# A change to a kernel

A Trainium2 kernel in raw Bass. Each change is traced through the code before it is run; then its result is given, and at the end why.

## The inputs

From the reference program:

~~~python
kernel_name = 'mk_gnn_resnorm_d4_gnn_r32_627f73'
~~~

The reference program's inputs, by name, type and shape:

~~~text
x: float32 [50000, 160]
src: int32 [25000]
dst: int32 [25000]
edge_attr_10: float32 [25000, 10]
edge_attr_16: float32 [25000, 16]
edge_attr_3: float32 [25000, 3]
edge_attr_4: float32 [25000, 4]
edge_attr_64: float32 [25000, 64]
node_vec1: float32 [50000, 1]
L0_gnn_gamma_s: float32 [64]
L0_gnn_beta_s: float32 [64]
L0_gnn_gamma_v: float32 [32]
L0_gnn_Ws_src: float32 [64, 64]
L0_gnn_Wv_src: float32 [32, 32]
L0_gnn_Ws_dst: float32 [64, 64]
L0_gnn_Wv_dst: float32 [32, 32]
L0_gnn_W_rbf: float32 [16, 224]
L0_gnn_W_alpha: float32 [96, 64]
L0_gnn_alpha_dot: float32 [1, 4, 16]
L0_gnn_Ws_val: float32 [96, 64]
L0_gnn_Wv_val: float32 [128, 32]
L0_gnn_Wg: float32 [64, 32]
L0_gnn_w2_ss: float32 [64]
L0_gnn_w2_sv: float32 [64]
L0_gnn_w2_vs: float32 [32]
L0_gnn_w2_vv0: float32 [32]
L0_gnn_w2_vv1: float32 [32]
L0_gnn_Ws_vlin: float32 [96, 64]
L0_gnn_Wv_vlin: float32 [128, 32]
L0_gnn_Wps: float32 [64, 64]
L0_gnn_Wpv: float32 [32, 32]
L1_gnn_lin1_ws: float32 [64, 64]
L1_gnn_lin1_wv: float32 [32, 32]
L1_gnn_fc_w1: float32 [64, 64]
L1_gnn_fc_w2: float32 [64, 224]
L1_gnn_sc_ws: float32 [64, 96]
L1_gnn_sc_wv: float32 [32, 32]
L1_gnn_lin2_ws: float32 [96, 96]
L1_gnn_lin2_wv: float32 [128, 32]
L2_gnn_W_si0: float32 [64, 64]
L2_gnn_W_si1: float32 [32, 32]
L2_gnn_W_l1_0: float32 [64, 64]
L2_gnn_W_l1_1: float32 [32, 32]
L2_gnn_W_l2_00: float32 [64, 64]
L2_gnn_W_l2_10: float32 [32, 64]
L2_gnn_W_l2_01: float32 [64, 32]
L2_gnn_W_l2_11: float32 [32, 32]
L2_gnn_W_fc1: float32 [10, 100]
L2_gnn_W_fc2: float32 [100, 192]
L3_gnn_W_skip0: float32 [64, 96]
L3_gnn_W_skip1: float32 [32, 32]
L3_gnn_W_nl0: float32 [64, 64]
L3_gnn_W_nl1: float32 [32, 32]
L3_gnn_W_fc1: float32 [64, 64]
L3_gnn_W_fc2: float32 [64, 224]
L3_gnn_W_out_s: float32 [96, 96]
L3_gnn_W_out_v: float32 [128, 32]
~~~

## The kernel

This version passes the check below. Parts that the changes do not touch are left out, as marked.

~~~python
from contextlib import ExitStack
import concourse.bass as bass
from concourse import mybir
F32 = mybir.dt.float32
BF16 = mybir.dt.bfloat16
I32 = mybir.dt.int32
ALU = mybir.AluOpType
ACT = mybir.ActivationFunctionType
AX = mybir.AxisListType
P = 128
N, E = 50000, 25000
S, V, H = 64, 32, 4
V3, C = 3 * V, S + 3 * V
HS, HV = S // H, V // H
Q = 4
GRP = Q * P
# ... lines 17 to 24 left out
XW = 164
TW = 192
# ... lines 27 to 32 left out
K_LAST = K_PIDX + 1
K_HALF = K_LAST + 1
KW = K_HALF + 16
def weight_plan():
    plan, at = {}, 0
# ... lines 38 to 41 left out
    for L, (hs, at_rows, hid, sw) in enumerate(((128, 32, 0, 160), (128, 64, 64, 96), (128, 10, 100, 64), (64, 64, 64, 96))):
# ... lines 43 to 70 left out
PLAN, WW = weight_plan()
def build(nc, x_in, attr_in, keys_in, w_in, wscale_in, const_in, out, stop_after=4):
    with ExitStack() as ctx:
        def sb(name, shape, dt=F32):
            return ctx.enter_context(nc.sbuf_tensor("sb_" + name, shape, dt))
        sems = {}
# ... lines 77 to 87 left out
        con = sb("con", [P, KW])
# ... lines 89 to 93 left out
        def W(name, r0=0, r1=None, c0=0, c1=None):
            rows, at, cols = PLAN[name]
            return w[r0:(rows if r1 is None else r1), at + c0:at + (cols if c1 is None else c1)]
        def col(k, rows=P):
            at = PLAN["cols"][1] + k
            return w[0:rows, at:at + 1]
        F = [ctx.enter_context(nc.psum_tensor(f"ps_f{k}", [P, 512], F32)) for k in range(4)]
        O = ctx.enter_context(nc.psum_tensor("ps_o", [P, Q, 512], F32))
        M = sb("M", [P, 2, Q, TW])
        G = sb("G", [P, 2, Q, TW])
# ... lines 104 to 111 left out
        def tmp(name, shape, dt=F32):
            return room.enter_context(nc.sbuf_tensor("sb_" + name, shape, dt))
# ... lines 114 to 138 left out
        HP = ET // 2
# ... lines 140 to 151 left out
        XG = tmp("XG", [P, 2, Q, S + C + V])
        XD = tmp("XD", [P, 2, Q, XW])
        XN = tmp("XN", [P, Q, 3 * P])
        DOT = tmp("DOT", [P, Q, 2 * V3])
        XSQ = tmp("XSQ", [P, Q, 2, C])
        STAT = tmp("STAT", [P, 2, 2, Q, 2])
        RST = tmp("RST", [P, 2, 2, Q, 2])
# ... lines 159 to 174 left out
        U = tmp("U", [P, 2, Q, V3])
# ... lines 176 to 181 left out
        LA = tmp("LA", [P, Q, S])
        SG = tmp("SG", [P, Q, V3])
# ... lines 184 to 192 left out
        TA = tmp("TA", [P, GRP])
        TV = tmp("TV", [P, GRP])
# ... lines 195 to 216 left out
        gathered = [sem("gathered0"), sem("gathered1")]
# ... lines 218 to 220 left out
        gate = sem("gate")
        ALL, CONV, CROSS, ZERO, L12 = (0, 1, 2, 3), (1, 2, 3), (0, 1, 3), (0,), (1, 2)
# ... lines 223 to 243 left out
        def on(eng, name, L, i, u, per=1, k=0):
            wait(eng, sems[name], i * (2 * per) + (base(name, L) * per + u * per + k + 1))
        def before(eng, name, L, i, u, per=1):
            wait(eng, sems[name], i * (2 * per) + (base(name, L) * per + u * per))
# ... lines 248 to 321 left out
        def prep_sync(sp):
            sp.dma_start(w[:, :], w_in).then_inc(loaded, 16)
            sp.dma_start(con[:, :], const_in).then_inc(loaded, 16)
# ... lines 325 to 340 left out
            for r, table in enumerate((by_dst, by_src)):
                key = table[:, KEY_OF[r]:KEY_OF[r] + 1]
                sp.dma_start(keys2[:, r, 1:2 * P + 1].unsqueeze(2), key[0:EP, :].rearrange("(p n) c -> p n c", p=HP), allow_slow_non_contiguous=True).then_inc(keys_in_rows, 16)
                sp.dma_start(keys2[:, r, 2 * P + 1:2 * P + 2].unsqueeze(2), key[1:EP + 1, :].rearrange("(p n) c -> p n c", p=HP)[:, 2 * P - 1:2 * P, :], allow_slow_non_contiguous=True).then_inc(keys_in_rows, 16)
                sp.wait_ge(zeroed, 2)
                sp.dma_start(keys2[1:HP, r, 0:1].unsqueeze(2), key[0:EP, :].rearrange("(p n) c -> p n c", p=HP)[0:HP - 1, 2 * P - 1:2 * P, :], allow_slow_non_contiguous=True).then_inc(keys_in_rows, 16)
            sp.wait_ge(run_step, ROW_STEPS["link"])
            sp.dma_start(new_key.rearrange("(p n) -> p n", p=HP), link2[:, :]).then_inc(links_stored, 16)
        def prep_vector(dve):
# ... lines 350 to 364 left out
            for name, c0, c1, factor in (("o2s", 0, S, 3), ("o2s", S, S + V, 6), ("o2s", S + V, 160, 3), ("o2v", 0, V3, 4), ("o2v", V3, 192, 5)):
                dve.tensor_scalar(W(name, c0=c0, c1=c1), W(name, c0=c0, c1=c1), col(factor, V3), None, ALU.mult).then_inc(setup_done["dve"], 1)
            dve.wait_ge(setup_done["pe"], 1)
            dve.tensor_copy(W("oab0", r1=S, c0=P, c1=P + V), F[0][0:S, 0:V]).then_inc(setup_done["dve"], 1)
            dve.tensor_copy(W("of0", c0=P, c1=P + V), F[0][:, V:2 * V]).then_inc(setup_done["dve"], 1)
# ... lines 370 to 394 left out
            for r in range(2):
                dve.tensor_tensor_scan(inc[:, r, :], onesj[:, :], cnt[:, r, :], 0.0, ALU.mult, ALU.add).then_inc(count_step, 1)
# ... lines 397 to 402 left out
            for r in range(2):
                dve.tensor_scalar(off[:, 1, r, :], offi[:, r, :], bcol[:, r:r + 1], None, ALU.add).then_inc(count_step, 1)
            def ranks(i, u):
# ... lines 406 to 409 left out
                dve.tensor_scalar(oht[:, u, :, :].rearrange("p r n -> p (r n)"), rows[:, 2 * P:4 * P], con[:, K_PIDX:K_PIDX + 1], None, ALU.is_equal).then_inc(c_oht, 1)
# ... lines 411 to 416 left out
            def places(i, u):
# ... lines 418 to 425 left out
                dve.tensor_tensor(pos_i[:, u, :], pos[:, u, :, 0], pos[:, u, :, 1], ALU.add).then_inc(c_posi, 1)
# ... lines 427 to 444 left out
            dve.scalar_tensor_tensor(row_to2[:, :, :], next_eq[:, :, :], BIG, here, ALU.mult, ALU.add).then_inc(run_step, 1)
# ... lines 446 to 452 left out
            dve.scalar_tensor_tensor(place4, same_tile[:, :, :].rearrange("p r (h n) -> p (r h) n", h=2), 1.0,
                                     con[0:HP, K_IOTA:K_IOTA + P].unsqueeze(1).broadcast_to([HP, 4, P]), ALU.subtract, ALU.mult).then_inc(run_step, 1)
            dve.wait_ge(run_step, ROW_STEPS["parts"])
            for r in range(2):
                dve.tensor_tensor_scan(last2[:, r, 2 * P - 1::-1], same_tile[:, r, 2 * P - 1::-1], place2[:, r, 2 * P - 1::-1],
                                       0.0, ALU.mult, ALU.add).then_inc(run_step, 1)
# ... lines 459 to 462 left out
            dve.scalar_tensor_tensor(carry4[:, :, :, P - 1:P], last4[:, :, :, 0:1], -1.0, prev4[:, :, :, 0:1], ALU.add, ALU.mult).then_inc(run_step, 1)
            dve.tensor_scalar(link2[:, :], prev_eq[:, 0, :], 1.0, -NEG, ALU.subtract, ALU.mult).then_inc(run_step, 1)
            dve.wait_ge(run_step, ROW_STEPS["link"])
            dve.tensor_scalar(carry4[:, :, :, P - 1:P], carry4[:, :, :, P - 1:P], -1.0, -1.0, ALU.mult, ALU.add).then_inc(run_step, 1)
# ... lines 467 to 473 left out
        def prep_tensor(pe):
            pe.wait_ge(setup_done["dve"], 2)
            pe.matmul(F[0][0:S, 0:V], W("vst"), W("wg"), start=True, stop=True)
            pe.matmul(F[0][:, V:2 * V], W("vst2"), W("wg"), start=True, stop=True).then_inc(setup_done["pe"], 1)
# ... lines 478 to 519 left out
            pe.sem_inc(gate, 1)
            for r in range(2):
                for h in range(2):
                    n = slice(h * P, (h + 1) * P)
                    for k, src in enumerate((last2, carry2)):
                        at = (k * 2 + h) * HP
                        pe.transpose(F[r][:, at:at + HP], src[:, r, n], ident[0:HP, 0:HP])
                    at = (r * 2 + h) * HP
# ... lines 528 to 538 left out
        def prep_pool(pool):
            def diagonals(t, u):
                wait(pool, c_row, t - 1)
                pool.sem_inc(gate, 1)
                pool.tensor_tensor(dg[:, u, :, :, :], ident.unsqueeze(1).unsqueeze(1).broadcast_to([P, 3, 2, P]),
                                   byte_f[:, :, :, bass.ds(t, 1)].broadcast_to([P, 3, 2, P]), ALU.mult).then_inc(c_dg, 1)
# ... lines 545 to 547 left out
            def scatter(i, u):
                pool.wait_ge(row_in[u], i * 16 + 16)
                pool.wait_ge(c_posi, i * 2 + (u + 1))
                pool.sem_inc(gate, 1)
# ... lines 552 to 564 left out
        def two_before(eng, name, L, i, u, per=1):
            before(eng, name, L, i, u - 1, per)
# ... lines 567 to 574 left out
        def edge_sync(sp, L):
# ... lines 576 to 579 left out
            def load(i, u):
# ... lines 581 to 587 left out
                if L == 0:
                    two_before(sp, "d_mb", L, i, u)
                    sp.dma_start(MK[:, u, 0:GRP], links[bass.ds(i * 2 + u, 1), :].broadcast_to([H, GRP])).then_inc(link_ready[u], 16)
# ... lines 591 to 598 left out
        def gathered_base(L):
            return 16 * Q * HALF * (L + 1 if L else 0)
        def edge_pool(pool, L):
            stores_before(pool, L)
            def gather(i, u):
                pool.wait_ge(row_ready[u], i * 16 + 16 * (HALF * L + 1))
                pool.sem_inc(gate, 1)
                for q in range(Q):
                    idx = A[:, u, q, OTHER[L]:OTHER[L] + 1].bitcast(I32)
                    pool.indirect_dma_start(out=XG[:, u, q, S:S + XW], out_offset=None, in_=X_OF[L],
                                            in_offset=bass.IndirectOffsetOnAxis(ap=idx, axis=0)).then_inc(gathered[u], 16)
                    if L == 0:
                        idx = A[:, u, q, KEY[L]:KEY[L] + 1].bitcast(I32)
                        pool.indirect_dma_start(out=XD[:, u, q, :], out_offset=None, in_=X_OF[L],
                                                in_offset=bass.IndirectOffsetOnAxis(ap=idx, axis=0)).then_inc(gathered[u], 16)
            def cross(i, u, k):
                on(pool, f"a_dx{k}", L, i, u)
                pool.tensor_tensor(xd(C1[:, u, :, :]), xd(DX[:, u, :, V:4 * V]), bd(ER[:, u, :, 2:5]), ALU.mult)
                pool.tensor_tensor(xd(C2[:, u, :, :]), xd(DX[:, u, :, 2 * V:5 * V]), bd(ER[:, u, :, 1:4]), ALU.mult).then_inc(sems[f"l_c{k}"], 1)
            def dot(src, dst, i, u, wait, name):
                on(pool, wait, L, i, u)
                pool.tensor_tensor(dst.rearrange("p q (d x) -> p q d x", x=3), src.rearrange("p q (d x) -> p q d x", x=3),
                                   ER[:, u, :, 0:3].unsqueeze(2).broadcast_to([P, Q, V, 3]), ALU.mult).then_inc(sems[name], 1)
            def prepare(i, u):
                if L == 0:
                    on(pool, "d_er", L, i, u)
# ... lines 625 to 634 stand in the diff
                if L == 3:
                    on(pool, "d_sq", L, i, u)
                    pool.tensor_tensor(KN[:, u, :], SM3[:, u, :, 0], con[:, K_HALF:K_HALF + Q], ALU.pow).then_inc(sems["l_rn"], 1)
                before(pool, "d_dt", L, i, u)
                dot(XG[:, u, :, 2 * S:2 * S + V3], DOT[:, :, 0:V3], i, u, "d_er", "l_dot")
# ... lines 640 to 660 stand in the diff
                    on(pool, "a_g", L, i, u)
                pool.sem_inc(gate, 1)
                for q in range(Q):
                    src = (M if L else G)[:, u, q, :]
                    pool.indirect_dma_start(out=TABLE[L], out_offset=bass.IndirectOffsetOnAxis(ap=IDX[:, u, q:q + 1], axis=0),
                                            in_=src, in_offset=None, bounds_check=NP - 1, oob_is_err=False).then_inc(scattered[u], 16)
# ... lines 667 to 673 stand in the diff
            k_at = ATR[L]
            def flip(bank, rows, src, name):
                pe.sem_inc(gate, 1)
                for q in range(Q):
                    ins = pe.transpose(bank[0:rows, q * P:(q + 1) * P], src(q), ident)
                ins.then_inc(sems[name], 1)
            def product(bank, name, lhsT, rhs):
                pe.matmul(bank[0:lhsT.shape[1], :], lhsT, rhs, start=True, stop=True).then_inc(sems[name], 1)
            def turn(i, u):
                xs = XG[:, u, :, :]
                if L == 0:
# ... lines 685 to 696 stand in the diff
                if L in L12:
                    on(pe, "l_se", L, i, u)
                before(pe, "d_p3", L, i, u)
                flip(F[0], HSK[L], (lambda q: xs[:, q, 0:P]) if L < 3 else (lambda q: xs[:, q, S:2 * S]), "p_xts")
                before(pe, "d_p5" if L != 2 else "a_v", L, i, u)
                flip(F[1], P, lambda q: xs[:, q, 2 * S:2 * S + P], "p_xtv")
                before(pe, "d_p1", L, i, u)
                flip(F[2], k_at, lambda q: A[:, u, q, ATC[L]:ATC[L] + k_at], "p_at")
            def scalars(i, u):
                if L:
                    on(pe, "a_at", L, i, u)
                    before(pe, "a_hid", L, i, u)
                    pe.sem_inc(gate, 1)
                    product(F[3], "p_hid", W(f"fc{L}"), AT[0:k_at, u, :])
                on(pe, "a_xts", L, i, u)
                product(F[0], "p_hs", W(f"hs{L}"), XTs[0:HSK[L], u, :])
            def hidden(u):
                return HID[0:HIDK[L], u, :] if L else AT[0:k_at, u, :]
            def vectors(i, u):
                on(pe, "a_xtv", L, i, u)
                if L:
                    product(F[1], "p_hv", W(f"hv{L}"), XTv[:, u, :])
                else:
                    on(pe, "a_xtd", L, i, u)
                    pe.matmul(F[1][:, :], W("hv0"), XTv[:, u, :], start=True, stop=False)
                    pe.matmul(F[1][:, :], W("hvd0"), XTd[:, :], start=False, stop=True).then_inc(sems["p_hv"], 1)
            def scalar_weights(i, u):
                on(pe, ("a_at", "d_hid", "a_hid", "a_hid")[L], L, i, u)
                product(F[2], "p_wab", W(f"wab{L}"), hidden(u))
            def vector_weights(i, u):
                on(pe, "a_s2", L, i, u)
                product(F[0], "p_w3", W(f"w34{L}"), hidden(u))
            def cross_weights(i, u):
                if L in CROSS:
                    on(pe, "a_v", L, i, u)
                    product(F[1], "p_w5", W(f"w5{L}"), hidden(u))
            def outputs(i, u):
                on(pe, "d_p3", L, i, u)
# ... lines 735 to 742 stand in the diff
                    pe.matmul(O[:, q, 0:sw + V], P1[:, u, e], W(f"oab{L}"), start=True, stop=False, skip_group_check=True)
                    pe.matmul(O[:, q, 0:sw], P3[:, u, e], W(f"of{L}"), start=False, stop=True, skip_group_check=True)
                    ins = pe.matmul(O[:, q, sw + V:sw + V + V3], P3[:, u, e], W(f"oc{L}"), start=True, stop=True, skip_group_check=True)
                    if L in CROSS:
                        ins = pe.matmul(O[:, q, sw + V + V3:sw + V + 2 * V3], P5[0:V3, u, e], W(f"od{L}"), start=True, stop=True, skip_group_check=True)
                ins.then_inc(sems["p_out"], 1)
            def sum_rows(i, u, q):
                to = O[:, q, MAT[L]:MAT[L] + MW[L]]
                pe.matmul(to, SEL[:, u, q, :], MSG[:, u, q, 0:MW[L]], start=True, stop=False, skip_group_check=True)
                if q:
                    on(pe, "a_sum", L, i, u, per=Q, k=q - 1)
                    prev = M[:, u, q - 1, 0:MW[L]]
                else:
                    prev = M[:, 1 - u, Q - 1, 0:MW[L]] if L else MPS[:, 0:MW[L]]
                pe.matmul(to, CAR[:, u, q, :], prev, start=False, stop=True, skip_group_check=True).then_inc(sems["p_sum"], 1)
# ... lines 758 to 764 left out
            def body(i, u, more, more2):
                j, v = i + u, 1 - u
                outputs(i, u)
                if more:
# ... lines 769 to 772 left out
                for q, piece in enumerate((scalars, vectors, scalar_weights, vector_weights)):
                    sum_rows(i, u, q)
                    if more:
                        piece(j, v)
                        if q == 3:
# ... lines 778 to 784 stand in the diff
                    vectors(j, v)
                    on(pe, "a_at", 0, j, v)
                on(pe, "d_ae", 0, i, u)
                flip(F[3], H, lambda q: AE[:, q, :], "p_ae")
                if more:
                    scalar_weights(j, v)
                    vector_weights(j, v)
                on(pe, "d_mb", 0, i, u)
                pe.sem_inc(gate, 1)
                for q in range(Q):
                    pe.matmul(F[3][:, q * H:(q + 1) * H], MB[:, q * P:(q + 1) * P], con[0:H, K_ID:K_ID + H], start=True, stop=True)
                pe.matmul(F[3][:, 16:16 + H], MB[:, 0:1].to_broadcast([H, P]), con[0:H, K_ID:K_ID + H], start=True, stop=True).then_inc(sems["p_mc"], 1)
                if more:
                    cross_weights(j, v)
                on(pe, "d_dot", 0, i, u)
                if more:
                    on(pe, "d_p1", 0, j, v)
                    on(pe, "d_p3", 0, j, v)
                flip(F[2], V3, lambda q: SG[:, q, :], "p_ta")
# ... lines 804 to 806 left out
                for q in range(Q):
                    e = slice(q * P, (q + 1) * P)
                    pe.matmul(O[:, q, 0:160], TA[0:V3, e], W("o2s"), start=True, stop=True, skip_group_check=True)
                    ins = pe.matmul(O[:, q, 160:352], TV[0:V3, e], W("o2v"), start=True, stop=True, skip_group_check=True)
                ins.then_inc(sems["p_out2"], 1)
                on(pe, "d_car", 0, i, u)
                on(pe, "d_msg", 0, i, u)
# ... lines 814 to 819 stand in the diff
                on(pe, "a_fs", 0, i, u)
# ... lines 821 to 830 stand in the diff
            def move(dst, src, name, wait, i, u, **kw):
                on(act, wait, L, i, u)
                if kw:
                    act.activation(dst, src, **kw).then_inc(sems[name], 1)
                else:
                    act.copy(dst, src).then_inc(sems[name], 1)
            def spread_d(i, u, k, at):
                act.copy(DX[:, u, :, 0:V3], O[:, :, at:at + V3])
                act.copy(DX[:, u, :, V3:160], O[:, :, at:at + 2 * V]).then_inc(sems[f"a_dx{k}"], 1)
            def squares(i, u):
                on(act, "d_cent", L, i, u)
                act.activation(XSQ[:, :, :, 0:S], XN[:, :, 0:P].rearrange("p q (r c) -> p q r c", r=2), ACT.Square)
                act.activation(XSQ[:, :, 0, S:C], XG[:, u, :, 2 * S:2 * S + V3], ACT.Square)
                act.activation(XSQ[:, :, 1, S:C], XD[:, u, :, S:C], ACT.Square).then_inc(sems["a_sq"], 1)
            def turned(i, u):
                if L == 0:
                    move(XTs[:, u, :], F[0][:, :], "a_xts", "p_xts", i, u, func=ACT.Identity, scale=col(0), bias=col(1))
                    move(XTv[:, u, :], F[1][:, :], "a_xtv", "p_xtv", i, u, func=ACT.Identity, scale=col(2))
                    move(XTd[:, :], F[2][:, :], "a_xtd", "p_xtd", i, u, func=ACT.Identity, scale=col(2))
# ... lines 850 to 854 left out
            def scalars(i, u):
                if L == 1:
                    move(HSG[0:S, :], F[3][0:S, :], "a_sig", "p_hid", i, u, func=ACT.Tanh, scale=0.5)
                    act.copy(HID[0:S, u, :], F[3][0:S, :]).then_inc(sems["a_hid"], 1)
# ... lines 859 to 863 left out
            def sum_rows(i, u, q):
                on(act, "p_sum", L, i, u, per=Q, k=q)
                act.copy(M[:, u, q, 0:MW[L]], O[:, q, MAT[L]:MAT[L] + MW[L]]).then_inc(sems["a_sum"], 1)
# ... lines 867 to 870 left out
            def body(i, u, more, more2):
                j, v = i + u, 1 - u
                on(act, "p_out", L, i, u)
                if L in CROSS:
                    spread_d(i, u, 1, 224)
                act.copy(MSG[:, u, :, 0:SW[L]], O[:, :, 0:SW[L]]).then_inc(sems["a_msg_s"], 1)
                if more:
                    turned(j, v)
                wait(act, scattered[u], i * (16 * Q) + 16 * Q * (HALF * L))
                sum_rows(i, u, 0)
                if more:
                    scalars(j, v)
                sum_rows(i, u, 1)
                if more:
# ... lines 885 to 896 stand in the diff
                    vectors(j, v)
                move(AET[:, :], F[3][0:H, :], "a_ae", "p_ae", i, u)
                on(act, "p_mc", L, i, u)
                act.copy(MC[:, u, :, :].rearrange("p q h -> p (q h)"), F[3][:, 0:16]).then_inc(sems["a_mc"], 1)
                on(act, "d_sub", L, i, u)
                act.activation(MSG[:, u, :, C:C + H], AE[:, :, :], ACT.Exp).then_inc(sems["a_exp"], 1)
                on(act, "d_res", L, i, u)
# ... lines 904 to 927 stand in the diff
            DVE_GATHER = 16 * Q * (2 if L == 0 else 1)
            tables = 1 if L == 3 else 0
            def direction(i, u):
                dve.wait_ge(gathered[u], i * DVE_GATHER + gathered_base(L) + DVE_GATHER)
                at = A4 + 1
                if L in L12:
                    e4 = A[:, u, :, A4:A4 + 4]
                    dve.tensor_tensor(e4, e4, XG[:, u, :, S + C:S + C + 1].to_broadcast([P, Q, 4]), ALU.mult).then_inc(sems["d_kc"], 1)
                    on(dve, "d_kc", L, i, u)
                elif L == 3:
                    a3 = A[:, u, :, A3:A3 + 3]
                    dve.tensor_tensor(U[:, u, :, 0:3], a3, a3, ALU.mult).then_inc(sems["d_kc"], 1)
                    on(dve, "d_kc", L, i, u)
                    dve.tensor_reduce(SM3[:, u, :, 0:1], U[:, u, :, 0:3], AX.X, ALU.add).then_inc(sems["d_sq"], 1)
                    on(dve, "l_rn", L, i, u)
                    dve.tensor_tensor(A[:, u, :, A4:A4 + 3], a3, KN[:, u, :].unsqueeze(2).broadcast_to([P, Q, 3]), ALU.mult).then_inc(sems["d_rhat"], 1)
                    on(dve, "d_rhat", L, i, u)
                    at = A4
                if L != 3:
                    dve.tensor_copy(ER[:, u, :, 5:6], A[:, u, :, A4:A4 + 1])
                dve.tensor_copy(ER[:, u, :, 0:3], A[:, u, :, at:at + 3])
# ... lines 949 to 965 stand in the diff
                wait(dve, scattered[u], i * (16 * Q) + 16 * Q * (HALF * L))
                cols = con[:, K_IOTA:K_IOTA + P].unsqueeze(1).broadcast_to([P, Q, P])
                dve.tensor_copy(IDX[:, u, :], ROW_TO[:, tables, tiles])
                dve.tensor_tensor(SEL[:, u, :, :], cols, LAST[:, tables, tiles].unsqueeze(2).broadcast_to([P, Q, P]), ALU.is_equal)
                dve.tensor_tensor(CAR[:, u, :, :], cols, CARRY[:, tables, tiles].unsqueeze(2).broadcast_to([P, Q, P]), ALU.is_equal).then_inc(sems["d_car"], 1)
            def mult(dst, bank, src, rows, wait, name, i, u):
                on(dve, wait, L, i, u)
                dve.tensor_tensor(dst[0:rows, u, :], bank[0:rows, :], src[0:rows, u, :], ALU.mult).then_inc(sems[name], 1)
# ... lines 974 to 978 left out
            def cross_products(i, u):
                if L in CROSS:
                    mult(P5, F[1], VT, V3, "p_w5", "d_p5", i, u)
            def vectors(dst, i, u, k, b, c, e0, cross):
                last = f"d_v{k}"
                out4 = xd(dst)
                ins = dve.tensor_tensor(out4, bx(O[:, :, b:b + V]), bd(ER[:, u, :, 0:3]), ALU.mult)
                if not e0:
                    ins.then_inc(sems[f"d_tb{k}"], 1)
                if e0:
                    dve.tensor_tensor(U[:, u, :, :], O[:, :, c:c + V3], ER[:, u, :, 5:6].to_broadcast([P, Q, V3]), ALU.mult).then_inc(sems[f"d_tb{k}"], 1)
                    add = U[:, u, :, :]
                else:
                    add = O[:, :, c:c + V3]
                on(dve, f"d_tb{k}", L, i, u)
                ins = dve.tensor_tensor(dst, dst, add, ALU.add)
                if not cross:
                    ins.then_inc(sems[last], 1)
                if cross:
                    on(dve, f"l_c{k}", L, i, u)
# ... lines 999 to 1006 stand in the diff
                on(dve, "d_mean", L, i, u)
                before(dve, "p_xtd", L, i, u)
                for r in range(2):
                    mean = STAT[:, u, 0, :, r:r + 1].to_broadcast([P, Q, S])
                    ins = dve.scalar_tensor_tensor(XN[:, :, r * S:(r + 1) * S], both[r][:, :, 0:S], float(S), mean, ALU.mult, ALU.subtract)
                ins.then_inc(sems["d_cent"], 1)
                on(dve, "a_sq", L, i, u)
                dve.tensor_reduce(STAT[:, u, 0, :, :].unsqueeze(3), XSQ[:, :, :, 0:S], AX.X, ALU.add)
                dve.tensor_reduce(STAT[:, u, 1, :, :].unsqueeze(3), XSQ[:, :, :, S:C], AX.X, ALU.add).then_inc(sems["d_st"], 1)
# ... lines 1016 to 1021 stand in the diff
                    dve.tensor_tensor(XN[:, :, sc], XN[:, :, sc], RST[:, u, 0, :, r:r + 1].to_broadcast([P, Q, S]), ALU.mult)
                    vc = slice(P + r * P, P + r * P + V3)
                    ins = dve.tensor_tensor(XN[:, :, vc], both[r][:, :, S:C], RST[:, u, 1, :, r:r + 1].to_broadcast([P, Q, V3]), ALU.mult)
                ins.then_inc(sems["d_xn"], 1)
            def silu(i, u):
                if L == 1:
                    on(dve, "a_sig", L, i, u)
                    dve.tensor_scalar(HSG[0:S, :], HSG[0:S, :], 0.5, 0.5, ALU.mult, ALU.add).then_inc(sems["d_hsg"], 1)
# ... lines 1030 to 1032 left out
            def body(i, u, more, more2):
                on(dve, "a_msg_s", L, i, u)
                sw = SW[L]
                vectors(MSG[:, u, :, sw:sw + V3], i, u, 1, sw, sw + V, L in L12, L in CROSS)
                if more:
                    j, v = i + u, 1 - u
                    silu(j, v)
                    selectors(j, v)
                    scalar_products(j, v)
                    cross_products(j, v)
                if more2:
# ... lines 1044 to 1050 stand in the diff
                dve.tensor_reduce(AE[:, :, :].unsqueeze(3), LA[:, :, :].rearrange("p q (h c) -> p q h c", h=H), AX.X, ALU.add).then_inc(sems["d_ae"], 1)
                on(dve, "l_sg", L, i, u)
                on(dve, "d_v1", L, i, u)
                dve.tensor_tensor(xd(VV[:, :, :]), xd(VV[:, :, :]), bx(SG[:, :, S:V3]), ALU.mult).then_inc(sems["d_gate"], 1)
# ... lines 1055 to 1057 left out
                dve.tensor_reduce(SG[:, :, S:V3].unsqueeze(3), U[:, u, :, :].rearrange("p q (x d) -> p q d x", x=3), AX.X, ALU.add).then_inc(sems["d_dot"], 1)
                if more:
# ... lines 1060 to 1062 left out
                before(dve, "d_mf", L, i, u)
                dve.tensor_tensor_scan(MF[:, u, :], MK[:, u, 0:GRP], AET[:, :], MF[:, 1 - u, GRP - 1:GRP], ALU.add, ALU.max).then_inc(sems["d_mf"], 1)
                on(dve, "d_mf", L, i, u)
                dve.tensor_tensor_scan(MB[:, GRP - 1::-1], MK[:, u, GRP:0:-1], MF[:, u, GRP - 1::-1], NEG, ALU.add, ALU.max).then_inc(sems["d_mb"], 1)
                if more:
# ... lines 1068 to 1072 left out
                dve.tensor_scalar(RES[:, :], RES[:, :], 0.0, None, ALU.min).then_inc(sems["d_res"], 1)
                if more:
                    cross_products(j, v)
                on(dve, "a_res", L, i, u)
                before(dve, "a_sum", L, i, u, per=Q)
                old = M[:, 1 - u, Q - 1, :]
                heads(MPS[:, 0:S], old[:, 0:S], RES[:, :], HS)
# ... lines 1080 to 1085 stand in the diff
                on(dve, "d_link", L, i, u, per=4, k=LINK["hs"])
                dve.tensor_tensor(HS1[:, :, :], HS1[:, :, :], U[:, u, :, 0:S], ALU.add).then_inc(sems["d_hs"], 1)
                on(dve, "d_hs", L, i, u)
                ex = MSG[:, u, :, C:C + H]
# ... lines 1090 to 1092 left out
                on(dve, "d_v2", L, i, u)
                for k in range(3):
                    c = slice(S + k * V, S + (k + 1) * V)
                    ins = dve.tensor_tensor(MSG[:, u, :, c].rearrange("p q (h c) -> p q h c", h=H),
# ... lines 1097 to 1103 stand in the diff
                dve.reciprocal(DEN[:, :, :], DEN[:, :, :]).then_inc(sems["d_rden"], 1)
                on(dve, "d_rden", L, i, u)
                dve.tensor_tensor(MN[:, :, 0:S].rearrange("p q (h c) -> p q h c", h=H), M[:, u, :, 0:S].rearrange("p q (h c) -> p q h c", h=H),
                                  bd(DEN[:, :, :], HS), ALU.mult)
                for k in range(3):
                    c = slice(S + k * V, S + (k + 1) * V)
# ... lines 1110 to 1127 stand in the diff
        def loop_nodes(eng, body):
            for v in range(DEPTH):
                body(0, v, True, False)
# ... lines 1131 to 1135 left out
        def after(i, v, n=1):
# ... lines 1137 to 1139 left out
        def node_sync(sp, L):
# ... lines 1141 to 1145 left out
            gw = MW[L] if L else C
            width = XW if L < 3 else C
# ... lines 1148 to 1163 left out
        def node_tensor(pe, L):
# ... lines 1165 to 1168 left out
            def turn(i, v):
# ... lines 1170 to 1172 left out
                pe.sem_inc(gate, 1)
# ... lines 1174 to 1192 left out
        def node_scalar(act, L):
            scatters_before(act, L)
            def turned(i, v):
                onn(act, "n_lin", L - 1, i, v, back=2)
                onn(act, "n_xts", L - 1, i, v)
                act.copy(NTs[0:S, v % 2, :], F[2 * (v % 2)][0:S, :]).then_inc(sems["n_exts"], 1)
                onn(act, "n_xtv", L - 1, i, v)
                act.copy(NTv[0:V3, v % 2, :], F[2 * (v % 2) + 1][0:V3, :]).then_inc(sems["n_extv"], 1)
            def gates(i, v):
                onn(act, "n_ta" if L == 1 else "n_t", 0 if L == 1 else 2, i, v)
                act.activation(SIG[:, v % 2, :, :], T1[:, v % 2, :, 0:V3], ACT.Tanh, scale=0.5).then_inc(sems["n_sig"], 1)
# ... lines 1204 to 1224 left out
        def node_pool(pool, L):
            scatters_before(pool, L)
            def scale(i, v):
                u = v % 2
                if L in (1, 2):
                    onn(pool, "n_t", L - 1, i, v)
                    pool.tensor_tensor(T1[:, u, :, 0:MW[L]], T1[:, u, :, 0:MW[L]], XI[:, v, :, C:C + 1].to_broadcast([P, Q, MW[L]]), ALU.mult).then_inc(sems["n_ta"], 1)
                if L in (1, 3):
                    onn(pool, "n_sig", 0 if L == 1 else 1, i, v)
                    pool.sem_inc(gate, 1)
                    pool.tensor_scalar(SIG[:, u, :, :], SIG[:, u, :, :], 0.5, 0.5, ALU.mult, ALU.add).then_inc(sems["n_sg2"], 1)
            def deviation(i, v):
                u = v % 2
                onn(pool, "n_mv", L, i, v)
                pool.sem_inc(gate, 1)
                pool.tensor_scalar(RS[:, u, :].unsqueeze(2), MV[:, u, :, 1:2], 1.0, EPS, ALU.mult, ALU.add).then_inc(sems["n_rs0"], 1)
                onn(pool, "n_rs0", L, i, v)
                pool.tensor_tensor(RS[:, u, :], RS[:, u, :], con[:, K_HALF:K_HALF + Q], ALU.pow).then_inc(sems["n_rs"], 1)
# ... lines 1243 to 1248 left out
        def node_vector(dve, L):
# ... lines 1250 to 1254 left out
            def linear(i, v):
                if L:
# ... lines 1257 to 1259 left out
                    dve.tensor_tensor(T1[:, v % 2, :, 0:sw + V3], O[:, :, 0:sw + V3], GN[:, v, :, 0:sw + V3], ALU.add).then_inc(sems["n_t"], 1)
            def residual(i, v):
# ... lines 1262 to 1276 left out
                elif L == 2:
                    onn(dve, "n_ta", 1, i, v)
                    dve.tensor_tensor(y[:, :, 0:S], t[:, :, 0:S], xin[:, :, 0:S], ALU.add)
                    dve.tensor_tensor(chan(y[:, :, S:C]), perm(t[:, :, S:C]), chan(xin[:, :, S:C]), ALU.add).then_inc(sems["n_y"], 1)
                else:
# ... lines 1282 to 1286 left out
                    dve.tensor_tensor(chan(y[:, :, S:C]), perm(t[:, :, V3:2 * V3]), bd(SIG[:, u, :, S:V3], 3), ALU.mult).then_inc(sems["n_yv"], 1)
                    onn(dve, "n_yv", k, i, v)
                    dve.tensor_tensor(y, y, xin[:, :, 0:C], ALU.add).then_inc(sems["n_y"], 1)
            def moments(i, v):
# ... lines 1291 to 1296 left out
                dve.sem_inc(gate, 1)
# ... lines 1298 to 1348 left out
def pack(inputs):
# ... lines 1350 to 1352 left out
    def put(name, r0, c0, matrix, scale=1.0):
        at = PLAN[name][1] + c0
        wt[r0:r0 + matrix.shape[0], at:at + matrix.shape[1]] = matrix
        sc[r0:r0 + matrix.shape[0], at:at + matrix.shape[1]] = scale
    def put3(name, matrix, scale=1.0, c0=0, inner=False):
        if inner and PLAN[name][0] == P:
            put(name, V3, c0 + V3, matrix, scale)
        at = PLAN[name][1] + c0
# ... lines 1361 to 1464 left out
    for at, name in ((A64, "edge_attr_64"), (A4, "edge_attr_4"), (A10, "edge_attr_10"), (A16, "edge_attr_16"), (A3, "edge_attr_3")):
# ... lines 1466 to 1480 left out
~~~

## The check

Each version is built for the chip and then run in the instruction-level simulator with its race detector on. The run must end, and the outputs must be finite and agree with the reference within bounds. A version can fail by a data race, a semaphore race, a deadlock, NaN or inf, wrong values, a read of memory that it has not written, or a refusal by the build. The simulator fills memory that was never written with NaN and refuses most reads of bytes that still belong to an earlier tile.

## Change 1, to the kernel above

~~~diff
--- before.py
+++ after.py
@@ -625,10 +625,6 @@
                     before(pool, "p_at", L, i, u)
                     pool.tensor_tensor(RB[:, u, :, 0:16], A[:, u, :, A16:A16 + 16], ER[:, u, :, 5:6].to_broadcast([P, Q, 16]), ALU.mult)
                     pool.tensor_copy(RB[:, u, :, 16:32], A[:, u, :, A16:A16 + 16]).then_inc(sems["l_rb"], 1)
-                    on(pool, "d_var", L, i, u)
-                    pool.tensor_tensor(RST[:, u, :, :, :].rearrange("p a q r -> p (a q r)"),
-                                       STAT[:, u, :, :, :].rearrange("p a q r -> p (a q r)"),
-                                       con[:, K_HALF:K_HALF + 16], ALU.pow).then_inc(sems["l_rstd"], 1)
                     dot(XN[:, :, P:P + V3], DOT[:, :, 0:V3], i, u, "d_xn", "l_dot")
                     dot(XN[:, :, 2 * P:2 * P + V3], DOT[:, :, V3:2 * V3], i, u, "d_xn", "l_dot2")
                     return
@@ -640,21 +636,34 @@
                 if L in L12:
                     pool.tensor_tensor(XG[:, u, :, 0:S], XG[:, u, :, S:2 * S],
                                        ER[:, u, :, 5:6].to_broadcast([P, Q, S]), ALU.mult).then_inc(sems["l_se"], 1)
+            def deviations(i, u):
+                on(pool, "d_var", L, i, u)
+                pool.tensor_tensor(RST[:, u, :, :, :].rearrange("p a q r -> p (a q r)"),
+                                   STAT[:, u, :, :, :].rearrange("p a q r -> p (a q r)"),
+                                   con[:, K_HALF:K_HALF + 16], ALU.pow).then_inc(sems["l_rstd"], 1)
+            def attention(i, u):
+                cross(i, u, 1)
+                on(pool, "a_tanh", L, i, u)
+                pool.sem_inc(gate, 1)
+                pool.tensor_scalar(SG[:, :, :], SG[:, :, :], 0.5, 0.5, ALU.mult, ALU.add).then_inc(sems["l_sg"], 1)
+                on(pool, "d_la", L, i, u)
+                pool.tensor_tensor(LA[:, :, :], LA[:, :, :], W("adot").unsqueeze(1).broadcast_to([P, Q, S]), ALU.mult).then_inc(sems["l_la"], 1)
             def body(i, u, more, more2):
-                if L in CROSS:
-                    cross(i, u, 1)
-                if L == 0:
-                    on(pool, "d_la", L, i, u)
-                    pool.tensor_tensor(LA[:, :, :], LA[:, :, :], W("adot").unsqueeze(1).broadcast_to([P, Q, S]), ALU.mult).then_inc(sems["l_la"], 1)
-                    on(pool, "a_tanh", L, i, u)
-                    pool.sem_inc(gate, 1)
-                    pool.tensor_scalar(SG[:, :, :], SG[:, :, :], 0.5, 0.5, ALU.mult, ALU.add).then_inc(sems["l_sg"], 1)
-                if more2:
-                    gather(i + 1, u)
-                if L == 0:
+                if L in CONV:
+                    if L in CROSS:
+                        cross(i, u, 1)
+                    if more2:
+                        gather(i + 1, u)
+                        prepare(i + 1, u)
+                else:
+                    if more2:
+                        gather(i + 1, u)
+                        deviations(i + 1, u)
                     cross(i, u, 2)
-                if more2:
-                    prepare(i + 1, u)
+                    if more2:
+                        prepare(i + 1, u)
+                    if more:
+                        attention(i + u, 1 - u)
                 on(pool, "d_car", L, i, u)
                 on(pool, "a_sum", L, i, u, per=Q, k=Q - 1)
                 if L == 0:
@@ -667,7 +676,11 @@
             for u in range(2):
                 gather(0, u)
             for u in range(2):
+                if L == 0:
+                    deviations(0, u)
                 prepare(0, u)
+            if L == 0:
+                attention(0, 0)
             loop_edges(pool, body)
         def edge_tensor(pe, L):
             stores_before(pe, L)
@@ -685,12 +698,12 @@
                     on(pe, "d_dt", L, i, u)
                     two_before(pe, "a_fv", L, i, u)
                     flip(F[0], P, lambda q: XN[:, q, 0:P], "p_xts")
+                    two_before(pe, "a_g", L, i, u)
                     before(pe, "d_p5", L, i, u)
                     flip(F[1], P, lambda q: XN[:, q, P:2 * P], "p_xtv")
                     two_before(pe, "a_fs", L, i, u)
                     flip(F[2], P, lambda q: XN[:, q, 2 * P:3 * P], "p_xtd")
                     on(pe, "l_rb", L, i, u)
-                    two_before(pe, "d_res", L, i, u)
                     flip(F[3], k_at, lambda q: RB[:, u, q, :], "p_at")
                     return
                 on(pe, "d_dt", L, i, u)
@@ -735,8 +748,6 @@
                 if L in CROSS:
                     on(pe, "d_p5", L, i, u)
                 before(pe, "a_sum", L, i, u, per=Q)
-                if L == 0:
-                    before(pe, "a_g", L, i, u)
                 sw = PLAN[f"of{L}"][2]
                 for q in range(Q):
                     e = slice(q * P, (q + 1) * P)
@@ -778,7 +789,6 @@
                             cross_weights(j, v)
             def attention_body(i, u, more, more2):
                 j, v = i + u, 1 - u
-                outputs(i, u)
                 if more:
                     turn(j, v)
                     scalars(j, v)
@@ -814,6 +824,8 @@
                 on(pe, "d_mps", 0, i, u)
                 for q in range(Q):
                     sum_rows(i, u, q)
+                if more:
+                    outputs(j, v)
                 on(pe, "d_mn", 0, i, u)
                 flip(F[2], S, lambda q: MN[:, q, 0:S], "p_fs")
                 flip(F[0], V3, lambda q: MN[:, q, S:C], "p_fv")
@@ -821,10 +833,13 @@
                 on(pe, "a_fv", 0, i, u)
                 for q in range(Q):
                     e = slice(q * P, (q + 1) * P)
-                    pe.matmul(O[:, q, 176:176 + S], TA[0:S, e], W("fs"), start=True, stop=True, skip_group_check=True)
-                    ins = pe.matmul(O[:, q, 176 + S:176 + C], TV[0:V3, e], W("fv"), start=True, stop=True, skip_group_check=True)
+                    bank, at = F[1 + 2 * (q // 2)], q % 2 * C
+                    pe.matmul(bank[:, at:at + S], TA[0:S, e], W("fs"), start=True, stop=True, skip_group_check=True)
+                    ins = pe.matmul(bank[:, at + S:at + C], TV[0:V3, e], W("fv"), start=True, stop=True, skip_group_check=True)
                 ins.then_inc(sems["p_g"], 1)
             first(0, 0)
+            if L == 0:
+                outputs(0, 0)
             loop_edges(pe, body if L else attention_body)
         def edge_scalar(act, L):
             stores_before(act, L)
@@ -885,12 +900,13 @@
                     vectors(j, v)
                 sum_rows(i, u, 2)
                 sum_rows(i, u, 3)
+            def outputs(i, u):
+                on(act, "p_out", L, i, u)
+                spread_d(i, u, 1, 288)
+                act.activation(SG[:, :, :], O[:, :, S:160], ACT.Tanh, scale=0.5).then_inc(sems["a_tanh"], 1)
+                act.activation(LA[:, :, :], O[:, :, 0:S], ACT.Copy, scale=0.2).then_inc(sems["a_la"], 1)
             def attention_body(i, u, more, more2):
                 j, v = i + u, 1 - u
-                on(act, "p_out", L, i, u)
-                spread_d(i, u, 1, 288)
-                act.activation(LA[:, :, :], O[:, :, 0:S], ACT.Copy, scale=0.2).then_inc(sems["a_la"], 1)
-                act.activation(SG[:, :, :], O[:, :, S:160], ACT.Tanh, scale=0.5).then_inc(sems["a_tanh"], 1)
                 if more:
                     turned(j, v)
                     scalars(j, v)
@@ -904,24 +920,28 @@
                 act.activation(RES[:, :], RES[:, :], ACT.Exp).then_inc(sems["a_res"], 1)
                 move(TA[0:V3, :], F[2][0:V3, :], "a_ta", "p_ta", i, u)
                 move(TV[0:V3, :], F[0][0:V3, :], "a_tv", "p_tv", i, u)
+                if more2:
+                    squares(i + 1, u)
                 on(act, "p_out2", L, i, u)
                 spread_d(i, u, 2, 256)
                 act.copy(HS1[:, :, :], O[:, :, V3:160]).then_inc(sems["a_hs"], 1)
-                sum_rows(i, u, 0)
-                if more2:
-                    squares(i + 1, u)
-                for q in range(1, Q):
+                for q in range(Q):
                     sum_rows(i, u, q)
+                if more:
+                    outputs(j, v)
                 move(TA[0:S, :], F[2][0:S, :], "a_fs", "p_fs", i, u)
                 move(TV[0:V3, :], F[0][0:V3, :], "a_fv", "p_fv", i, u)
                 on(act, "p_g", L, i, u)
                 wait(act, scattered[u], i * (16 * Q))
-                act.copy(G[:, u, :, 0:C], O[:, :, 176:176 + C]).then_inc(sems["a_g"], 1)
+                for k in range(2):
+                    ins = act.copy(G[:, u, 2 * k:2 * k + 2, 0:C], F[1 + 2 * k][:, 0:2 * C].rearrange("p (q c) -> p q c", q=2))
+                ins.then_inc(sems["a_g"], 1)
             if L == 0:
                 squares(0, 0)
             first(0, 0)
             if L == 0:
                 squares(0, 1)
+                outputs(0, 0)
             loop_edges(act, body if L else attention_body)
         def edge_vector(dve, L):
             stores_before(dve, L)
@@ -949,17 +969,15 @@
                 dve.tensor_copy(ER[:, u, :, 3:5], A[:, u, :, at:at + 2]).then_inc(sems["d_er"], 1)
             def prepare(i, u):
                 direction(i, u)
-                if L == 0:
-                    normalise(i, u)
-                    for r, name in enumerate(("l_dot", "l_dot2")):
-                        on(dve, name, L, i, u)
-                        ins = dve.tensor_reduce(XN[:, :, P + r * P + V3:2 * P + r * P].unsqueeze(3),
-                                                DOT[:, :, r * V3:(r + 1) * V3].rearrange("p q (d x) -> p q d x", x=3), AX.X, ALU.add)
-                    ins.then_inc(sems["d_dt"], 1)
-                else:
-                    on(dve, "l_dot", L, i, u)
-                    dve.tensor_reduce(XG[:, u, :, 2 * S + V3:2 * S + P].unsqueeze(3),
-                                      DOT[:, :, 0:V3].rearrange("p q (d x) -> p q d x", x=3), AX.X, ALU.add).then_inc(sems["d_dt"], 1)
+                on(dve, "l_dot", L, i, u)
+                dve.tensor_reduce(XG[:, u, :, 2 * S + V3:2 * S + P].unsqueeze(3),
+                                  DOT[:, :, 0:V3].rearrange("p q (d x) -> p q d x", x=3), AX.X, ALU.add).then_inc(sems["d_dt"], 1)
+            def dots(i, u):
+                for r, name in enumerate(("l_dot", "l_dot2")):
+                    on(dve, name, L, i, u)
+                    ins = dve.tensor_reduce(XN[:, :, P + r * P + V3:2 * P + r * P].unsqueeze(3),
+                                            DOT[:, :, r * V3:(r + 1) * V3].rearrange("p q (d x) -> p q d x", x=3), AX.X, ALU.add)
+                ins.then_inc(sems["d_dt"], 1)
             def selectors(i, u):
                 tiles = bass.ds((i * 2 + u) * Q, Q)
                 two_before(dve, "p_sum", L, i, u, per=Q)
@@ -999,8 +1017,9 @@
                     dve.tensor_tensor(C1[:, u, :, :], C1[:, u, :, :], C2[:, u, :, :], ALU.subtract).then_inc(sems[f"d_w{k}"], 1)
                     on(dve, f"d_w{k}", L, i, u)
                     dve.tensor_tensor(dst, dst, C1[:, u, :, :], ALU.add).then_inc(sems[last], 1)
-            def normalise(i, u):
+            def variances(i, u):
                 both = (XG[:, u, :, S:S + C], XD[:, u, :, 0:C])
+                dve.wait_ge(gathered[u], i * DVE_GATHER + gathered_base(L) + DVE_GATHER)
                 for r in range(2):
                     ins = dve.tensor_reduce(STAT[:, u, 0, :, r:r + 1], both[r][:, :, 0:S], AX.X, ALU.add)
                 ins.then_inc(sems["d_mean"], 1)
@@ -1016,6 +1035,8 @@
                 on(dve, "d_st", L, i, u)
                 dve.tensor_scalar(STAT[:, u, 0, :, :], STAT[:, u, 0, :, :], 1.0 / S, float(S * S) * EPS, ALU.mult, ALU.add)
                 dve.tensor_scalar(STAT[:, u, 1, :, :], STAT[:, u, 1, :, :], 1.0 / V, EPS, ALU.mult, ALU.add).then_inc(sems["d_var"], 1)
+            def normalise(i, u):
+                both = (XG[:, u, :, S:S + C], XD[:, u, :, 0:C])
                 on(dve, "l_rstd", L, i, u)
                 for r in range(2):
                     sc = slice(r * S, (r + 1) * S)
@@ -1044,7 +1065,7 @@
                     prepare(i + 1, u)
             def attention_body(i, u, more, more2):
                 j, v = i + u, 1 - u
-                on(dve, "a_tanh", L, i, u)
+                on(dve, "a_la", L, i, u)
                 dve.tensor_tensor(LA[:, :, :], LA[:, :, :], O[:, :, 0:S], ALU.max).then_inc(sems["d_la"], 1)
                 vectors(VV[:, :, :], i, u, 1, 160, 192, False, True)
                 on(dve, "l_la", L, i, u)
@@ -1080,6 +1101,8 @@
                 for k in range(3):
                     heads(MPS[:, S + k * V:S + (k + 1) * V], old[:, S + k * V:S + (k + 1) * V], RES[:, :], HV)
                 dve.tensor_tensor(MPS[:, C:C + H], old[:, C:C + H], RES[:, :], ALU.mult).then_inc(sems["d_mps"], 1)
+                if more2:
+                    variances(i + 1, u)
                 on(dve, "a_exp", L, i, u)
                 on(dve, "a_hs", L, i, u)
                 dve.tensor_tensor(U[:, u, :, 0:S], O[:, :, 0:S], ER[:, u, :, 5:6].to_broadcast([P, Q, S]), ALU.mult).then_inc(sems["d_link"], 1)
@@ -1097,7 +1120,8 @@
                                             VV[:, :, k * V:(k + 1) * V].rearrange("p q (h c) -> p q h c", h=H), bd(ex, HV), ALU.mult)
                 ins.then_inc(sems["d_msg"], 1)
                 if more2:
-                    prepare(i + 1, u)
+                    direction(i + 1, u)
+                    normalise(i + 1, u)
                 on(dve, "a_sum", L, i, u, per=Q, k=Q - 1)
                 dve.tensor_scalar(DEN[:, :, :], M[:, u, :, C:C + H], 1e-16, None, ALU.add).then_inc(sems["d_link"], 1)
                 on(dve, "d_link", L, i, u, per=4, k=LINK["den"])
@@ -1110,18 +1134,27 @@
                     ins = dve.tensor_tensor(MN[:, :, c].rearrange("p q (h c) -> p q h c", h=H), M[:, u, :, c].rearrange("p q (h c) -> p q h c", h=H),
                                             bd(DEN[:, :, :], HV), ALU.mult)
                 ins.then_inc(sems["d_mn"], 1)
+                if more2:
+                    dots(i + 1, u)
             def heads(dst, src, factor, n):
                 dve.tensor_tensor(dst.rearrange("p (h c) -> p h c", h=H), src.rearrange("p (h c) -> p h c", h=H),
                                   factor.unsqueeze(2).broadcast_to([P, H, n]), ALU.mult)
-            prepare(0, 0)
+            def prepare_attention(i, u):
+                variances(i, u)
+                direction(i, u)
+                normalise(i, u)
+                dots(i, u)
             if L:
+                prepare(0, 0)
                 prepare(0, 1)
+            else:
+                prepare_attention(0, 0)
             silu(0, 0)
             selectors(0, 0)
             scalar_products(0, 0)
             cross_products(0, 0)
             if L == 0:
-                prepare(0, 1)
+                prepare_attention(0, 1)
             loop_edges(dve, body if L else attention_body)
         LINK = {"vy": 0, "res": 1, "hs": 2, "den": 3}
         PASSES = NG // DEPTH
~~~

### Trace

1. The diff, hunk by hunk.
- Pool `prepare`: the `ALU.pow` block (`STAT` to `RST`, `l_rstd`) moves out.
- Pool `body`: new `deviations` and `attention`. For L = 0 the order becomes gather, deviations(i+1,u), cross 2, prepare, attention of the next tile, scatter.
- Pool prologue: `deviations(0,u)`, `attention(0,0)`.
- PE `turn`: adds `two_before(pe, "a_g", ...)`, drops the `d_res` wait (banks `F[1]`, `F[3]`).
- PE `outputs`: drops `before a_g`. It is called after `sum_rows` for tile (j,v), and once in the prologue.
- PE final product: goes to `F[1]`, `F[3]` instead of `O` columns 176:336.
- ACT: new `outputs` (`DX`, `SG`, `LA`), moved late; `squares` before `p_out2`; `G` copied from `F[1]`, `F[3]`.
- DVE: `prepare` is split into `variances`, `direction`, `normalise`, `dots`; the first wait becomes `a_la`.

Below, tile t stands for 2i+u.

2. Wait values. `before` waits for `i*(2*per) + base*per + u*per`. PE `outputs(j,v)` in body (0,0) has j=0, v=1 and per=4, so it waits for `a_sum` 4: all four sums of tile 0. In body (0,1), j=1, v=0 gives 8, tiles 0 and 1. A middle body t gives 4(t+1). The last body has `more` false, so no output is made for a missing tile.

3. Can `outputs(t+1)` overwrite something in `O` still needed? It writes columns 0:384 in the four banks (160+32+96+96). Readers of the preceding contents are ACT's earlier `spread_d(i, u, 1, 288)` (columns 352:384), `vectors` 2, the `U` product with `O[:, :, 0:S]`, ACT's `spread_d(i, u, 2, 256)` and the `HS1` copy, then ACT's sum copies. PE passes `on(pe, "d_msg", 0, i, u)` before the sums; DVE passed `a_hs` and `l_c2` before that increment, and `l_c2` follows `a_dx2`. The `a_sum` wait of step 2 covers the sum copies. The old wait on `a_g` protected columns 176:336, which no longer hold the node message. Closed.

4. Is the new home of the node message free? q=0,1 use `F[1]` at 0 and 160; q=2,3 use `F[3]` likewise; 320 columns is 1280 bytes of a 2 KiB bank.
- `F[1]` last held `p_w5` of tile t+1, read by DVE into `P5`. `outputs(j,v)` waits `d_p5` before the product is issued. In the last body there is no new `w5`, and the previous `outputs` waited for the old one.
- `F[3]` last held the `MB` products. ACT copies 0:16 as `a_mc`. A later read of 16:20, if on DVE before `d_res`, is covered too. The chain is `d_res`, `a_res`, `d_mps`, and PE waits `d_mps` before the sums. ACT issues `a_mc` before `a_res` on a queue that the Trainium skill (PSUM) gives as strict FIFO.

Each product has `start=True, stop=True` and nothing accumulates, so a later `start` in the same bank clears bits only, as the Trainium skill (PSUM Partial Sum Buffer) states. The two column halves are disjoint. Closed.

5. The reverse direction: does the next writer of `F[1]`, `F[3]` wait for the `G` copies? `turn(t+1)` in body t runs `two_before(pe, "a_g", ...)`, a count of t, so tiles 0 to t-1 are copied. The product of t-1 was the last one issued. The wait precedes both the `F[1]` and the `F[3]` flips. `a_g` is on the second copy, after the first on one FIFO engine. For t+1 = 0 or 1 the value is -1 or 0 and is met. The removed `d_res` wait is implied: `a_g` of t-1 follows `p_g`, `d_mps`, `a_res`, `d_res`. Closed inside the loop.

6. In the layers after 0, `node_tensor` flips into `F[0]` to `F[3]`, as its ACT side shows (`F[2*(v%2)+1]`); at the end of layer 0 the next flips are those of `edge_tensor` for layer 1. PE itself does not wait for the final `a_g` in printed edge code. The head of `node_tensor`, lines 1165 to 1168, is left out; `node_scalar` and `node_pool` both open with `scatters_before`, and a scatter follows `a_g`. No printed line shows a fault here; a small uncertainty remains.

7. Single-buffered `SG` and `LA` are now written one body early. ACT `outputs(t+1)` follows `p_out(t+1)`, which PE issues after the sums of t. Readers of `SG` for t: Pool's `l_sg` scaling and the DVE gate, then PE's `p_ta` flips, whose completion ACT itself waited in `a_ta`. Last reader of `LA`: DVE `d_ae`, earlier than `d_msg`. The DVE write of `SG` columns S:V3 precedes `d_dot`, also waited. Closed. DVE now waits `a_la`, the last ACT read of `O`, so no ACT read remains in those banks when DVE starts.

8. `DX`, `C1`, `C2`, `ER` carry a slot. `spread_d(t+1, 1)` writes slot v, last read by Pool cross 2 of t-1, which DVE consumed before `d_msg(t-1)`. Pool cross 1 of t+1 writes `C1` slot v after `a_dx1(t+1)`, later than DVE's use for t-1. `ER` slot v is rewritten only in body t+1, after `l_c1` and `l_c2` of t+1. Closed.

9. Do early `variances(t+2)` damage `XN`, `STAT` or `XSQ`? It waits `gathered[u]` and `before(dve, "p_xtd", ...)`, that is t+2 flips counted, up to tile t+1; these three flips issue in order. Pool dots for t+1 were consumed by `dots(t+1)` on DVE. `XSQ` is rewritten after `d_cent(t+2)`, past the reductions of t+1. `STAT` and `RST` have a slot. `normalise` waits `l_rstd`, which follows `a_sq`, so ACT has read the centred `XN`. Closed.

10. Could the order deadlock? Pool in body t: gather(t+2), `d_var(t+2)`, cross 2, prepare, attention(t+1), scatter(t).
- `d_var(t+2)` comes from DVE before `l_c2(t)` is wanted; it needs ACT `squares`, which now stands before `p_out2` and after `a_ta`, `a_tv`. Those need PE flips that depend on `d_dot` and the gate, both earlier on DVE.
- `prepare(t+2)` needs `d_er`, after `d_msg(t)`; that needs `l_c2(t)`, issued before. `d_xn` follows `l_rstd`. DVE `dots` at the end of the body gets `l_dot2` from that prepare.
- attention(t+1) waits `d_la(t+1)`, DVE's first work in body t+1. To get there DVE needs nothing that Pool issues after attention. `a_la(t+1)` needs `p_out(t+1)`, before `d_mn` on PE.
- scatter(t) is then late. ACT's `G` copy in body t wants the scatter of t-2, and DVE `selectors(t+1)` wants that of t-1; the latter needs `d_la(t)`, already issued. No cycle.

11. Prologue and gather. DVE `prepare_attention(0,0)` meets Pool's `deviations(0,0)` then `prepare(0,0)`. ACT runs `first(0,0)`, `squares(0,1)`, `outputs(0,0)`; DVE's `variances(0,1)` follows `cross_products(0,0)` and needs `p_xtd` 1, `gathered[1]` and ACT's `squares(0,1)`. PE `outputs(0,0)` needs `d_p5(0,0)`. Pool `attention(0,0)` follows `prepare(0,1)`, so `l_c1` is available to body 0. Gather of t+2 still follows attention(t). The hidden waits in the row load are unchanged.

12. Operands: the two `G` copies are [128, 2, 160] fp32 from one bank each, on ACT, which may read PSUM. Pool touches only SBUF. No buffer is added, and the arithmetic is the same.

13. Forecast: no fault was found in the printed lines. The riskiest new access is PE's node message in `F[1]` and `F[3]`, closed on one side by `d_p5` and `d_mps`, on the other by `two_before(pe, "a_g", ...)`. The remaining doubt is the layer boundary of step 6. A pass is expected.

Verdict before the run: it passes the check (chance of passing: 80 in 100).

### Result

The version failed with a data race.

~~~text
PsumBankConflict: PSUM bank conflict (core 0): Activation READ(ps_f3) and the earlier PE WRITE(ps_f3) both use PSUM bank 3, partitions 0-31, and nothing orders them: the earlier instruction is PE instruction #6125 and engine Activation is only synchronized with PE instructions through #6121.
Prior Instruction I-3538 :  PE Matmult out=[dt.float32@ps_f3_set+384:[[512, 4], [1, 128]]] in=[dt.float32@sb_con_set:[[930, 128], [1, 128]], dt.float32@sb_AE_set+12:[[16, 128], [1, 4]]] start_tensor_calc=True stop_tensor_calc=True is_transpose=True tile_size=(128, 32) tile_position=(0, 0)  update:S[p_ae]++1
Current Instruction I-6152 : ACT TensorCopy out=[dt.float32@sb_G_set+384:[[1536, 128], [192, 2], [1, 160]]] in=[dt.float32@ps_f3_set:[[512, 128], [1, 320]]]  update:S[a_g]++1
~~~

## Trying a fix

The PE write named is the `q = 3` transpose of `flip(F[3], H, ..., "p_ae")` (column 384 = 3·128). The Activation read is the second `G` copy, 320 columns of `F[3]`; its destination 384 = 2·192 puts it in slot `u = 0`. PE #6125 is four past #6121, likely the four `AE` transposes after the last product.

The change moved the node message into `F[1 + 2 * (q // 2)]`, but its only release, `two_before(pe, "a_g", ...)`, stands in `turn`, which runs under `if more:`. In the last body PE passes from the previous tile's `p_g` to this flip with only `d_ae` between. Step 5 missed that body.

A repair needs `a_g` of all earlier tiles before the flip, which also covers the final product's `F[1]` and `F[3]` writes.

~~~diff
--- before.py
+++ after.py
@@ -795,4 +795,6 @@
                     vectors(j, v)
                     on(pe, "a_at", 0, j, v)
+                if not more:
+                    before(pe, "a_g", 0, i, u)
                 on(pe, "d_ae", 0, i, u)
                 flip(F[3], H, lambda q: AE[:, q, :], "p_ae")
~~~

For tile t the wait asks for t increments, the same count that `turn(t+1)` asks for in a middle body, so both `G` copies of tile t-1 end before `F[3]` is rewritten. ACT reaches them from `p_g` of t-1 and an older scatter, without PE's last body, so no cycle appears. Later bodies keep their waits. The remaining risk is a second fault in the last tile or at the layer boundary, where lines are left out. Chance of passing: 86 in 100.

The patched version passed the check.

The pass bears out the cause: with `a_g` awaited in the last body, the `p_ae` flip follows the `G` copies; the patched version was not run on a chip. This cures the fault. An unconditional `before` at the head of `attention_body` would order the flip too, but it was not run, and in the earlier bodies it would also hold the `F[0]` flip of `turn`. The definitions of `loop_edges` and `base` are left out, so it is inferred that `more` is false only in the last body and that the wait counts t. In layer 0 no body follows the last one; the patch leaves the waits of the earlier bodies as they were.

## Why change 1 failed

The rule: a bank that another engine reads must be released on every path to its next write in the same quadrant, including a trip where `more` is false. The passing kernel kept the message in `O`, with `before(pe, "a_g", L, i, u)` in `outputs`, which `attention_body` called outside any `more` test.

A chip is exposed too: the Trainium skill (PSUM) says a TensorE write concurrent with a ScalarE read in one bank and quadrant raises `PSUM_COLLISION`.

The trace in hindsight. Step 5 went wrong: "`turn(t+1)` in body t runs `two_before(pe, "a_g", ...)`" and "Closed inside the loop". It assumed that `turn` runs in every body.

Step 2 had already noted that `more` is false in the last body, but only for `outputs`. Step 4 named the `MB` products as the earlier occupant of `F[3]` and never listed the `p_ae` flip as a writer. Listing every `F[3]` write in a body with `more` false would have shown the gap.

Step 6 looked for the loose end at the node layer; the reported one lies inside the last edge body. Step 13 repeated the `a_g` closure as sufficient.

To carry over. When data moves to a different PSUM bank and the wait protecting it stands in a call made only under a condition such as `if more:`, list every writer of that bank on the trip that skips the call and check that each is still ordered after the reads, by that wait or by another.
